# A change to a kernel

A Trainium2 kernel in raw Bass. Each change is traced through the code before it is run; then its result is given, and at the end why.

## The inputs

From the reference program:

~~~python
kernel_name = 'mk_adaln_ffn_d1_seqx_r2_2e9d1d'
~~~

The reference program's inputs, by name, type and shape:

~~~text
x: float32 [8, 512, 2048]
itok_B_0_23: int32 [8]
L0_cond_W: float32 [2048, 2048]
L0_cond_b: float32 [2048]
L0_cond_lora_As: float32 [32, 2048, 16]
L0_cond_lora_Bs: float32 [32, 16, 2048]
L0_ffn_route_w: float32 [8, 2048]
L0_ffn_A: float32 [8, 16, 2048]
L0_ffn_Bw: float32 [8, 2048, 16]
~~~

## The kernel

This version passes the check below. Lines that stand in the diff are not repeated here, as marked.

~~~python
from contextlib import ExitStack
import concourse.bass as bass
from concourse import mybir
ALU = mybir.AluOpType
ACT = mybir.ActivationFunctionType
AX_X = mybir.AxisListType.X
F32 = mybir.dt.float32
F32R = mybir.dt.float32r
I32 = mybir.dt.int32
P = 128
GROUP = 32
NGROUPS = P // GROUP
def adaln_ffn(nc, xT, slot_of, W, PT, bias, loraA, loraB, BwT, outT):
    NB, NQ, _, PC, T = xT.shape
    C = NQ * PC
    NP2 = C // 2
    NWB, NWH, _, WO, WI = W.shape
    E = 8
    R = 16
    ER = E * R
# ... lines 21 to 29 stand in the diff
    SRING = 4
    NWP = NWB * NWH
    PT_PARTS = [(0, 2), (2, 4), (4, 8), (8, 12), (12, 16)]
    NPT = len(PT_PARTS)
    OPEN = NWB // 2
    ORDER = [(blk, part) for part in range(NWH) for blk in range(OPEN)] + [
        (blk, part) for blk in range(OPEN, NWB) for part in range(NWH)]
    DONE = [max(n for n in range(NWP) if ORDER[n][0] == blk) + 1 for blk in range(NWB)]
    NPIECES = NB * NQ
    assert ER == P and WI == 2 * P and NWB == NP2 and NB * R == P and BIAS_ROW < GROUP
    ctx = ExitStack()
    with ctx:
        def sb(name, shape, dt=F32, scope=ctx):
            return scope.enter_context(nc.sbuf_tensor(name, shape, dt))
        def psum(name, shape):
            return ctx.enter_context(nc.psum_tensor(name, shape, F32))
        def sem(name):
            return ctx.enter_context(nc.semaphore(name))
        phase1 = ExitStack()
        w_ring = sb("w_ring", [P, WRING, WO, WI], F32, phase1)
        phase1.close()
        x_hi = sb("x_hi", [P, SRING, 2, T], F32R)
        x_lo = sb("x_lo", [P, SRING, 2, T], F32R)
        assert WRING == 2 * SRING and WO * WI == 2 * T
# ... lines 54 to 78 stand in the diff
        m_lo = sb("m_lo", [P, C, ER], F32R)
        ext = [sb(f"ext{i}", [P, C, GROUP]) for i in range(2)]
# ... lines 81 to 107 stand in the diff
        d_w = [sem(f"d_w{i}") for i in range(WRING)]
# ... lines 109 to 122 stand in the diff
        def x_landed(eng, k):
            eng.wait_ge(d_x[k % XRING], 16 * (k // XRING + 1))
        def x_pair(u, j):
# ... lines 126 to 138 stand in the diff
            if blk == 3:
                return [(bank_r, 6, 1), (bank_l, 7, 1)]
            return [(bank_out[blk % 2], 2 * blk, 2)]
        M_LOTS = [sum(len(w_banks(b)) for b in range(blk + 1)) for blk in range(NWB)]
        def out_banks(u, j):
            nt = UNITS[u][2]
            if nt == T:
                return bank_out[j % 2][:, :, :]
            return bank_out[j // 2 % 2][:, j % 2, :].rearrange("p (i t) -> p i t", i=2)
        def pairs_added(u, j):
            if UNITS[u][2] == T:
                return NP2 * u + j - 1
            if UNITS[u - 1][2] == T and j < 4:
                return NP2 * u - 1 + j // 2
            return NP2 * u + j - 3
        block = ctx.enter_context(nc.Block())
        @block.sync
        def _(sp):
            def load_w(n):
                if n >= WRING:
                    sp.wait_ge(t_w, n - WRING + 1)
                blk, part = ORDER[n]
                if n == 0:
                    sp.dma_start(w_ring[:, 0, 0:WO // 2, :], W[blk, part, :, 0:WO // 2, :]).then_inc(d_w_first, 16)
                    sp.dma_start(w_ring[:, 0, WO // 2:WO, :], W[blk, part, :, WO // 2:WO, :]).then_inc(d_w[0], 16)
                else:
                    sp.dma_start(w_ring[:, n % WRING, :, :], W[blk, part]).then_inc(d_w[n % WRING], 16)
            def load_x(k):
                slot = k % XRING
# ... lines 168 to 174 stand in the diff
                sp.wait_ge(v_out, (k + 1) * (PC // 2))
                sp.dma_start(outT[k // NQ, k % NQ], x_ring[:, k % XRING, :, :]).then_inc(d_out[k % XRING], 16)
            for n in range(NWP):
                load_w(n)
                if n in (1, 3, 5):
                    k = 2 + n // 2
                    c0, c1 = PT_PARTS[k]
                    sp.dma_start(pt[:, c0:c1, :], PT[:, c0:c1, :]).then_inc(d_pt[k], 16)
                if n == 7:
                    sp.dma_start(bias_sb[:, :], bias).then_inc(d_bias, 16)
                if n == BW_AT:
                    sp.dma_start(bw_raw, BwT).then_inc(d_bw, 16)
                if n >= NWP - 4 * NQ and n % 4 == 3:
                    load_x((n - NWP + 4 * NQ) // 4)
            for k in range(NQ, XRING):
                load_x(k)
            LAG = 2
            LAST = NPIECES - NQ
            for k in range(LAST):
                store(k)
                if k >= LAG and k - LAG + XRING < NPIECES:
                    load_x(k - LAG + XRING)
            for u in range(NB - 1, NU):
                b, t0, nt = UNITS[u]
                for j in range(NP2):
                    sp.wait_ge(v_out, NP2 * u + j + 1)
                    q, c = 2 * j // PC, 2 * j % PC
                    sp.dma_start(outT[b, q, :, c:c + 2, t0:t0 + nt], x_pair(u, j)).then_inc(d_last, 16)
            for s in range(XRING):
                sp.wait_ge(d_out[s], 16 * len(range(s, LAST, XRING)))
# ... lines 205 to 230 stand in the diff
                if u == 2:
                    pool.wait_ge(d_la, 16 * (NB - 2))
# ... lines 233 to 254 stand in the diff
                c0, c1 = PT_PARTS[k]
                act.dma_start(pt[:, c0:c1, :], PT[:, c0:c1, :]).then_inc(d_pt[k], 16)
            act.dma_start(slots[:, :], slot_of).then_inc(d_slots, 16)
            act.wait_ge(d_slots, 16)
            slot = [act.value_load(slots[0:1, b:b + 1], min_val=0, max_val=NSLOTS - 1) for b in range(NB)]
            def load_a(b0, b1):
                for b in range(b0, b1):
                    act.dma_start(la[:, b, :, :].rearrange("p c r -> p (c r)"),
                                  loraA[bass.ds(slot[b], 1), :, :].rearrange("s p n -> p (s n)")).then_inc(
                                      d_la0 if b < 2 else d_la, 16)
            def copy(out, in_, done):
                act.activation(out, in_, ACT.Copy).then_inc(done, 1)
            def m_block(n):
                act.wait_ge(t_w, DONE[n])
                for bank, c, k in w_banks(n):
                    sums = bank[:, :, 0:PN] if k == 2 else bank[:, 0:PN].unsqueeze(1)
                    copy(m_hi[:, c:c + k, :], sums[:, :, E:PN], a_m)
# ... lines 272 to 292 stand in the diff
                m_block(n)
            def split_hi(u, j):
                b, _, nt = UNITS[u]
                g = NP2 * u + j
                if u == 0 and j < SRING:
                    act.wait_ge(t_w, NWP - WRING + j + 1)
                elif g >= SRING:
                    act.wait_ge(t_main, g - SRING + 1)
                x_landed(act, NQ * b + 2 * j // PC)
                copy(x_hi[:, g % SRING, :, 0:nt], x_pair(u, j), a_xhi)
            for j in range(SRING):
# ... lines 304 to 336 stand in the diff
                dve.tensor_tensor(out, a, b, ALU.subtract).then_inc(done, 1)
            def m_block(n):
                for i, (bank, c, k) in enumerate(w_banks(n)):
                    sums = bank[:, :, 0:PN] if k == 2 else bank[:, 0:PN].unsqueeze(1)
                    dve.wait_ge(a_m, 3 * (M_LOTS[n] - len(w_banks(n)) + i + 1))
                    sub(m_lo[:, c:c + k, :], sums[:, :, E:PN], m_hi[:, c:c + k, :], v_m)
            dve.memset(warm[:, :], 0.0).then_inc(v_warm, 1)
            dve.wait_ge(d_bias, 16)
            for c in range(C):
                for k in range(NPT):
                    if c == PT_PARTS[k][0]:
                        dve.wait_ge(d_pt[k], 16)
                if c == 0:
                    dve.tensor_scalar(pb_sum[0][:, :], pt[:, 0, :], bias_sb[:, 0:1], None, ALU.mult).then_inc(v_pb, 1)
                else:
                    dve.wait_ge(v_pb, c)
# ... lines 353 to 371 stand in the diff
                m_block(n)
            def split_lo(u, j):
                nt = UNITS[u][2]
                g = NP2 * u + j
                if u == 0 and j < SRING:
                    dve.wait_ge(t_w, NWP - SRING + j + 1)
                elif g >= SRING:
# ... lines 379 to 430 stand in the diff
                dve.tensor_tensor(x, out_banks(u, j), x, ALU.add).then_inc(v_out, 1)
            dve.wait_ge(g_const, CONSTS)
            for j in range(SRING):
# ... lines 434 to 449 stand in the diff
                weigh_lo(u)
                if u >= 1:
                    for j in range(NP2 - HELD[u] + 1, NP2):
                        add_x(u - 1, j)
            for j in range(NP2):
                add_x(NU - 1, j)
        @block.tensor
        def _(pe):
            mm = pe.matmul
            def w_piece(n):
                blk, part = ORDER[n]
                if part == 0 and blk >= OPEN:
                    pe.wait_ge(v_m, M_LOTS[blk - OPEN if blk < OPEN + 2 else blk - 2])
                halves = ((0, WO // 2), (WO // 2, WO)) if n == 0 else ((0, WO),)
                for o0, o1 in halves:
                    if o1 == WO:
                        pe.wait_ge(d_w[n % WRING], 16 * (n // WRING + 1))
                    else:
                        pe.wait_ge(d_w_first, 16)
                    for i in range(2):
                        bank = w_banks(blk)[i][0][:, 0:PN] if len(w_banks(blk)) == 2 else w_banks(blk)[0][0][:, i, 0:PN]
                        for o in range(o0, o1):
                            k = part * WO + o
                            for p in range(NPT):
                                if blk == 0 and i == 0 and k == PT_PARTS[p][0]:
                                    pe.wait_ge(d_pt[p], 16)
                            last = mm(bank, w_ring[:, n % WRING, o, i * P:(i + 1) * P],
                                      pt[:, k, :], start=(k == 0), stop=(k == C - 1))
                last.then_inc(t_w, 1)
            pe.wait_ge(v_warm, 1)
            for _ in range(WARM_UP):
                mm(bank_h[:, :], warm[:, 0:P], warm[:, :], start=True, stop=True)
            for n in range(BP_AT):
                w_piece(n)
            pe.wait_ge(g_lb, 1)
            pe.wait_ge(v_m, M_LOTS[OPEN - 1])
            for c in range(C):
                last = mm(bank_l[:, 0:PN], lb_cols[:, c, :, :].rearrange("p b r -> p (b r)"), pt[:, c, :],
                          start=(c == 0), stop=(c == C - 1))
# ... lines 489 to 505 stand in the diff
                if u == 0 and j < 2:
                    pe.wait_ge(v_m, M_LOTS[-1])
                else:
                    pe.wait_ge(v_out, pairs_added(u, j))
                if u == 0 and j == 0:
                    pe.wait_ge(v_bw, 1)
                if j == 0:
                    pe.wait_ge(v_whlo, u + 1)
                hi, lo = wh_hi[u % 2][:, 0:nt], wh_lo[u % 2][:, 0:nt]
                for i in range(2):
                    o = slice((2 * j + i) * P, (2 * j + i + 1) * P)
                    out = out_banks(u, j)[:, i, :]
                    mm(out, bw_hi[:, o], hi, start=True, stop=False)
# ... lines 519 to 529 stand in the diff
                        if c % PC == 0:
                            x_landed(pe, NQ * b + c // PC)
                        if u == 0 and c % 2 == 0:
                            pe.wait_ge(a_m, 3 * M_LOTS[c // 2])
                        last = mm(bank_e[g * GROUP:(g + 1) * GROUP, 0:nt], ext[u % 2][:, c, :], x_pair(u, c // 2)[:, c % 2, :],
# ... lines 535 to 541 stand in the diff
                for j in range(NP2):
                    g = NP2 * u + j
                    pe.wait_ge(v_xlo, g + 1)
                    for i in range(2):
                        c = 2 * j + i
                        hi, lo = x_hi[:, g % SRING, i, 0:nt], x_lo[:, g % SRING, i, 0:nt]
                        mm(h, m_hi[:, c, :], hi, start=(c == 0), stop=False)
                        mm(h, m_hi[:, c, :], lo, start=False, stop=False)
                        last = mm(h, m_lo[:, c, :], hi, start=False, stop=(c == C - 1))
                    last.then_inc(t_main, 1)
                    if j == LOG_AT:
# ... lines 553 to 569 stand in the diff
            for j in range(NP2):
                out_pair(NU - 1, j)
def kernel(x, itok_B_0_23, L0_cond_W, L0_cond_b, L0_cond_lora_As, L0_cond_lora_Bs, L0_ffn_route_w, L0_ffn_A, L0_ffn_Bw):
    import numpy as np
    import concourse.bacc as bacc
    from concourse.bass_utils import run_bass_kernel_spmd
    x, slot_of, W, bias, loraA, loraB, route_w, A, Bw = (np.asarray(a) for a in (
        x, itok_B_0_23, L0_cond_W, L0_cond_b, L0_cond_lora_As, L0_cond_lora_Bs, L0_ffn_route_w, L0_ffn_A, L0_ffn_Bw))
    nb, t, d = x.shape
    dout, din = W.shape
    nslots, _, r = loraA.shape
    e = route_w.shape[0]
    c, pc, wblock, wo = d // P, 4, 2 * P, 4
    arrays = {
        "xT": x.reshape(nb, t, c // pc, pc, P).transpose(0, 2, 4, 3, 1),
        "slot_of": slot_of.reshape(1, nb),
        "W": W.reshape(dout // (wo * P), wo, P, din // wblock, wblock).transpose(3, 0, 2, 1, 4),
        "PT": np.concatenate([route_w, A.reshape(e * r, dout)]).reshape(e * r + e, dout // P, P).transpose(2, 1, 0),
        "bias": bias.reshape(dout // P, P).T,
        "loraA": loraA.reshape(nslots, c, P, r).transpose(0, 2, 1, 3).reshape(nslots, P, c * r),
        "loraB": loraB.reshape(nslots, r, dout // P, P).transpose(0, 3, 2, 1).reshape(nslots, P, dout // P * r),
        "BwT": Bw.transpose(0, 2, 1).reshape(e * r, dout),
    }
    arrays = {name: np.ascontiguousarray(a) for name, a in arrays.items()}
    nc = bacc.Bacc("TRN2", target_bir_lowering=False, num_devices=1)
    ins = [nc.dram_tensor(name, a.shape, mybir.dt.from_np(a.dtype), kind="ExternalInput").ap() for name, a in arrays.items()]
    outT = nc.dram_tensor("outT", arrays["xT"].shape, F32, kind="ExternalOutput").ap()
    adaln_ffn(nc, *ins, outT)
    got = run_bass_kernel_spmd(nc, [arrays], core_ids=[0]).results[0]["outT"]
    return np.ascontiguousarray(got.transpose(0, 4, 1, 3, 2).reshape(nb, t, d))
~~~

## The check

Each version is built for the chip and then run in the instruction-level simulator with its race detector on. The run must end, and the outputs must be finite and agree with the reference within bounds. A version can fail by a data race, a semaphore race, a deadlock, NaN or inf, wrong values, a read of memory that it has not written, or a refusal by the build. The simulator fills memory that was never written with NaN and refuses most reads of bytes that still belong to an earlier tile.

## Change 1, to the kernel above

~~~diff
--- before.py
+++ after.py
@@ -21,9 +21,7 @@
     PN = ER + E
     SCALING = 32 / R
     NSLOTS = loraA.shape[0]
-    TQ = T // P
     BIAS_ROW = E + R
-    BLK = T // GROUP
     STACK = 3 * GROUP
     XRING = 12
     WRING = 8
@@ -54,25 +52,25 @@
         x_ring = sb("x_ring", [P, XRING, PC, T])
         lb = x_ring[:, 8, :, :].rearrange("p c t -> p (c t)").rearrange("p (b c r) -> p b c r", b=NB, c=C)
         bw_raw = x_ring[:, 9, :, :].rearrange("p c t -> p (c t)")
-        place = x_ring[:, 10, 0:2, :].rearrange("p c t -> p (c t)").rearrange("p (b g j) -> p b g j", b=NB, g=NGROUPS)
         lb_cols = x_ring[:, 11, :, :].rearrange("p c t -> p (c t)").rearrange("p (c b r) -> p c b r", b=NB, c=C)
-        EARLY = range(8, 12)
+        EARLY = (8, 9, 11)
         phase1 = ExitStack()
         pt = sb("pt", [P, C, PN], F32, phase1)
-        g_a = sb("g_a", [P, NB, PN], F32, phase1)
+        g_a = sb("g_a", [GROUP, NB, PN], F32, phase1)
         bp = sb("bp", [P, PN], F32, phase1)
-        gz = sb("gz", [P, PN], F32, phase1)
+        pb = sb("pb", [1, PN], F32, phase1)
         warm = sb("warm", [P, T], mybir.dt.bfloat16, phase1)
-        z_route = sb("z_route", [P, PN], F32, phase1)
-        to_bias_row = sb("to_bias_row", [P, NGROUPS, GROUP], F32, phase1)
-        spread0 = sb("spread0", [P, E, R], F32, phase1)
+        ones = sb("ones", [P, 1], F32, phase1)
+        beats0 = sb("beats0", [P, E, R], F32, phase1)
         phase1.close()
-        e_part = sb("e_part", [GROUP, NGROUPS, T])
-        logt = sb("logt", [GROUP, BLK, GROUP])
+        e_top = sb("e_top", [2 * GROUP, T])
+        e_two = sb("e_two", [2 * GROUP, T])
+        e_odd = sb("e_odd", [GROUP, T])
+        e_sum = sb("e_sum", [GROUP, T])
         wh_hi = [sb(f"wh_hi{i}", [P, T], F32R) for i in range(2)]
         wh_lo = [sb(f"wh_lo{i}", [P, T], F32R) for i in range(2)]
-        h_sb = sb("h_sb", [P, T])
-        assert C * PN + NB * PN + 3 * PN + 2 * P + T // 2 <= 10 * T, "the second lot covers the first"
+        wh = sb("wh", [P, T])
+        assert C * PN + NB * PN + 2 * PN + P + 1 + T // 2 <= 9 * T, "the second lot covers the first"
         pb_sum = [sb(f"pb_sum{i}", [P, PN]) for i in range(2)]
         bias_sb = sb("bias_sb", [P, C])
         m_hi = sb("m_hi", [P, C, ER], F32R)
@@ -81,27 +79,22 @@
         la = sb("la", [P, NB, C, R])
         bw_hi = sb("bw_hi", [P, C * P], F32R)
         bw_lo = sb("bw_lo", [P, C * P], F32R)
-        g_st = sb("g_st", [P, NB, PN], F32R)
-        e_bias = sb("e_bias", [GROUP, 1])
+        g_st = sb("g_st", [STACK, NB, 3, ER], F32R)
+        g_h, g_own, g_rival = g_a[:, :, E:PN], g_a[:, :, 0:E].unsqueeze(3).broadcast_to([GROUP, NB, E, R]), (
+            g_a[:, :, 0:E].unsqueeze(2).broadcast_to([GROUP, NB, R, E]))
+        G_PARTS = ((0, g_h, lambda ap: ap), (1, g_own, lambda ap: ap.rearrange("p b (e r) -> p b e r", e=E)),
+                   (2, g_rival, lambda ap: ap.rearrange("p b (r e) -> p b r e", e=E)))
+        e_bias = sb("e_bias", [2 * GROUP, 1])
         e_st = sb("e_st", [STACK, T], F32R)
         slots = sb("slots", [1, NB], I32)
-        prefer = sb("prefer", [GROUP, E])
-        top = sb("top", [GROUP, BLK])
-        top_split = sb("top_split", [GROUP, BLK, 2], F32R)
-        is_top = sb("is_top", [GROUP, BLK, E])
-        score = sb("score", [GROUP, BLK, E])
-        best = sb("best", [GROUP, BLK])
-        one_hot = sb("one_hot", [GROUP, BLK, E])
-        spread = sb("spread", [P, ER], F32R)
-        w_tok = sb("w_tok", [GROUP, BLK, GROUP])
-        w_rows = sb("w_rows", [GROUP, T])
-        w_er = sb("w_er", [P, T], F32R)
+        beats = sb("beats", [P, ER], F32R)
+        all_beaten = sb("all_beaten", [P, 1])
+        ahead = sb("ahead", [P, T], F32R)
         bank_e = psum("bank_e", [P, T])
         bank_h = psum("bank_h", [P, T])
         bank_r = psum("bank_r", [P, T])
         bank_l = psum("bank_l", [P, T])
         bank_out = [psum(f"bank_out{i}", [P, 2, T]) for i in range(2)]
-        g_banks = [(bank_e, 0, 3), (bank_h, 3, 6), (bank_r, 6, NB)]
         d_slots, d_bias, d_bw, d_lb, d_la0, d_la = (sem(n) for n in ("d_slots", "d_bias", "d_bw", "d_lb", "d_la0", "d_la"))
         d_pt = [sem(f"d_pt{i}") for i in range(NPT)]
         d_w_first = sem("d_w_first")
@@ -109,14 +102,15 @@
         d_x = [sem(f"d_x{i}") for i in range(XRING)]
         d_out = [sem(f"d_out{i}") for i in range(XRING)]
         d_last = sem("d_last")
+        d_g = sem("d_g")
         g_zero, g_const, g_lb, g_ext = sem("g_zero"), sem("g_const"), sem("g_lb"), sem("g_ext")
-        g_sum = sem("g_sum")
-        t_pb, t_bp, t_g, t_w = (sem(n) for n in ("t_pb", "t_bp", "t_g", "t_w"))
-        t_ext, t_main, t_log, t_stack, t_route, t_out = (sem(n) for n in ("t_ext", "t_main", "t_log", "t_stack", "t_route", "t_out"))
-        a_spread, a_bp, a_ghi, a_bw, a_m = (sem(n) for n in ("a_spread", "a_bp", "a_ghi", "a_bw", "a_m"))
-        a_xhi, a_e, a_ehi, a_w, a_h, a_wh = (sem(n) for n in ("a_xhi", "a_e", "a_ehi", "a_w", "a_h", "a_wh"))
-        v_warm, v_pb, v_gz, v_g, v_glo, v_elo, v_bw, v_m, v_xlo, v_top, v_route, v_wh, v_whlo, v_out = (
-            sem(n) for n in ("v_warm", "v_pb", "v_gz", "v_g", "v_glo", "v_elo", "v_bw", "v_m", "v_xlo", "v_top", "v_route", "v_wh", "v_whlo", "v_out"))
+        t_pb, t_bp, t_w = (sem(n) for n in ("t_pb", "t_bp", "t_w"))
+        t_ext, t_main, t_log, t_rival, t_stack, t_count, t_out = (
+            sem(n) for n in ("t_ext", "t_main", "t_log", "t_rival", "t_stack", "t_count", "t_out"))
+        a_beats, a_bp, a_ghi, a_bw, a_m = (sem(n) for n in ("a_beats", "a_bp", "a_ghi", "a_bw", "a_m"))
+        a_xhi, a_top, a_odd, a_ehi, a_log, a_wh = (sem(n) for n in ("a_xhi", "a_top", "a_odd", "a_ehi", "a_log", "a_wh"))
+        v_warm, v_pb, v_glo, v_bw, v_m, v_xlo, v_two, v_sum, v_elo, v_ahead, v_w, v_wh, v_whlo, v_out = (
+            sem(n) for n in ("v_warm", "v_pb", "v_glo", "v_bw", "v_m", "v_xlo", "v_two", "v_sum", "v_elo", "v_ahead", "v_w", "v_wh", "v_whlo", "v_out"))
         UNITS = [(b, 0, T) for b in range(NB - 1)] + [(NB - 1, t, T // 2) for t in (0, T // 2)]
         NU = len(UNITS)
         HELD = [2] * (NU - 1) + [3]
@@ -126,13 +120,12 @@
             b, t0, nt = UNITS[u]
             k = NQ * b + 2 * j // PC
             return x_ring[:, k % XRING, 2 * j % PC:2 * j % PC + 2, t0:t0 + nt]
-        CONSTS = E + 1 + 1 + NGROUPS + 1 + 2
         WARM_UP = 6
         BW_AT = 19
-        BP_AT, G_AT = 20, 24
-        EHI_AT, ELO_AT, LOG_AT, W_AT = 5, 1, 4, 3
-        SUMS = 3
-        TOPS = 9
+        BP_AT = 20
+        TWO_AT, ODD_AT, SUM_AT, EHI_AT, ELO_AT = 0, 0, 1, 1, 2
+        LOG_AT, AHEAD_AT, COUNT_AT, W_AT = 4, 5, 6, 7
+        CONSTS = 1 + (2 + E - 1) + 1 + (E - 1) + 1
         def w_banks(blk):
             if blk == 2:
                 return [(bank_e, 4, 1), (bank_h, 5, 1)]
@@ -168,7 +161,7 @@
                 if k >= XRING:
                     sp.wait_ge(d_out[slot], 16 * (k // XRING))
                 elif slot in EARLY:
-                    sp.wait_ge(t_g, len(g_banks))
+                    sp.wait_ge(t_bp, 1)
                     sp.wait_ge(v_bw, 1)
                 sp.dma_start(x_ring[:, slot, :, :], xT[k // NQ, k % NQ]).then_inc(d_x[slot], 16)
             def store(k):
@@ -205,26 +198,28 @@
             sp.wait_ge(d_last, 16 * NP2 * (NU - NB + 1))
         @block.gpsimd
         def _(pool):
-            zeroed = (place, to_bias_row[:, :, :], z_route[:, :], e_bias[:, :], spread0[:, :, :], w_tok[:, :, :], w_er[:, :].bitcast(F32),
-                      ext[0][:, :, :], ext[1][:, :, :])
+            zeroed = (e_bias[:, :], g_a[:, :, :], ext[0][:, :, :], ext[1][:, :, :])
             for t in zeroed:
                 pool.memset(t, 0.0).then_inc(g_zero, 1)
-            for e in range(E):
-                pool.memset(prefer[:, e:e + 1], float(E - e)).then_inc(g_const, 1)
-            pool.wait_ge(g_zero, len(zeroed))
-            pool.memset(to_bias_row[:, :, BIAS_ROW:BIAS_ROW + 1], 1.0).then_inc(g_const, 1)
-            def where_zero(ap, value, base, pattern):
-                pool.affine_select(out=ap, in_=ap, compare_op=ALU.not_equal, fill=value, base=base,
-                                   pattern=pattern, channel_multiplier=1).then_inc(g_const, 1)
-            where_zero(place[:, :, :, E:E + R], SCALING, 0, [[-R, NB], [0, NGROUPS], [-1, R]])
-            where_zero(e_bias[:, :], 1.0, -BIAS_ROW, [[0, 1]])
-            for g in range(NGROUPS):
-                if g:
-                    pool.wait_ge(g_const, E + 3 + g)
-                where_zero(z_route[:, 0:E], 1.0, -GROUP * g, [[-1, E]])
-            where_zero(spread0[:, :, :], 1.0, 0, [[-1, E], [0, R]])
-            pool.wait_ge(g_const, CONSTS - 1)
-            where_zero(spread0[:, :, :], 1.0, -E, [[-1, E], [0, R]])
+            pool.memset(ones[:, :], 1.0).then_inc(g_const, 1)
+            pool.memset(beats0[:, :, :], 1.0).then_inc(g_zero, 1)
+            pool.memset(all_beaten[:, :], -0.5).then_inc(g_zero, 1)
+            pool.wait_ge(g_zero, len(zeroed) + 2)
+            def select(ap, keep, value, base, pattern, channel=1):
+                pool.affine_select(out=ap, in_=ap, compare_op=keep, fill=value, base=base,
+                                   pattern=pattern, channel_multiplier=channel).then_inc(g_const, 1)
+            select(e_bias[:, :], ALU.not_equal, 1.0, -BIAS_ROW, [[0, 1]])
+            select(g_a[:, :, 0:E], ALU.not_equal, 1.0, 0, [[0, NB], [-1, E]])
+            select(beats0[:, :, :], ALU.is_ge, 0.0, 0, [[-R, E], [0, R]])
+            pool.wait_ge(g_const, 4)
+            select(beats0[:, :, :], ALU.is_ge, 0.0, -1, [[R + 1, E], [0, R]], -1)
+            for e in range(1, E):
+                pool.wait_ge(g_const, 4 + e)
+                select(beats0[:, 0:e, :], ALU.not_equal, -1.0, -R * e, [[-1, e], [0, R]])
+            for e in range(1, E):
+                if e >= 2:
+                    pool.wait_ge(g_const, 4 + E + e - 1)
+                select(all_beaten[:, :], ALU.is_ge, e - 0.5, R * e - 1, [[0, 1]], -1)
             pool.wait_ge(d_lb, 16 * NB)
             pool.tensor_copy(lb_cols, lb.rearrange("p b c r -> p c b r")).then_inc(g_lb, 1)
             def load_ext(u):
@@ -233,22 +228,9 @@
                 if u >= 2:
                     pool.wait_ge(t_ext, u - 1)
                 pool.tensor_copy(ext[u % 2][:, :, E:E + R], la[:, UNITS[u][0], :, :]).then_inc(g_ext, 1)
-            def add_groups(u):
-                nt = UNITS[u][2]
-                part = e_part[:, :, 0:nt]
-                pool.wait_ge(a_e, NGROUPS * u + 2)
-                pool.tensor_tensor(part[:, 0, :], part[:, 0, :], part[:, 1, :], ALU.add).then_inc(g_sum, 1)
-                pool.wait_ge(a_e, NGROUPS * u + 4)
-                pool.tensor_tensor(part[:, 2, :], part[:, 2, :], part[:, 3, :], ALU.add).then_inc(g_sum, 1)
-                pool.wait_ge(g_sum, SUMS * u + 2)
-                pool.tensor_tensor(part[:, 0, :], part[:, 0, :], part[:, 2, :], ALU.add).then_inc(g_sum, 1)
             pool.wait_ge(d_la0, 16 * 2)
-            load_ext(0)
-            load_ext(1)
             for u in range(NU):
-                add_groups(u)
-                if u + 2 < NU:
-                    load_ext(u + 2)
+                load_ext(u)
         @block.scalar
         def _(act):
             for k in range(2):
@@ -272,21 +254,29 @@
                     for i in range(2):
                         copy(ext[i][:, c:c + k, 0:E], sums[:, :, 0:E], a_m)
             act.wait_ge(g_const, CONSTS)
-            copy(spread[:, :], spread0[:, :, :].rearrange("p e r -> p (e r)"), a_spread)
+            copy(beats[:, :], beats0[:, :, :].rearrange("p e r -> p (e r)"), a_beats)
             for n in range(NWB):
-                if n == 1:
+                if n == 0:
+                    act.wait_ge(t_w, 2)
                     for b in range(NB):
                         act.dma_start(lb[:, b, :, :].rearrange("p c r -> p (c r)"),
                                       loraB[bass.ds(slot[b], 1), :, :].rearrange("s p n -> p (s n)")).then_inc(d_lb, 16)
                     load_a(0, 2)
                 if n == BP_AT // NWH:
                     act.wait_ge(t_bp, 1)
-                    copy(bp[:, :], bank_l[:, 0:PN], a_bp)
-                if n == G_AT // NWH:
+                    act.activation(bp[:, :], bank_l[:, 0:PN], ACT.Copy, scale=float(SCALING)).then_inc(a_bp, 1)
+                    act.wait_ge(t_pb, 1)
+                    copy(pb[:, :], bank_r[0:1, 0:PN], a_bp)
+                    act.wait_ge(a_bp, 2)
+                    for b in range(NB):
+                        act.dma_start(g_a[E:E + R, b, :], bp[b * R:(b + 1) * R, :]).then_inc(d_g, 16)
+                    act.dma_start(g_a[BIAS_ROW:BIAS_ROW + 1, :, :], pb[:, :].unsqueeze(1).broadcast_to([1, NB, PN])).then_inc(d_g, 16)
                     load_a(2, NB)
                 if n == NWB - 1:
-                    act.wait_ge(v_g, len(g_banks))
-                    copy(g_st[:, :, :], g_a[:, :, :], a_ghi)
+                    act.wait_ge(d_g, 16 * (NB + 1))
+                    for k, part, form in G_PARTS:
+                        for i in range(2):
+                            copy(form(g_st[i * GROUP:(i + 1) * GROUP, :, k, :]), part, a_ghi)
                 if n == NWB - 2:
                     act.wait_ge(d_bw, 16)
                     copy(bw_hi[:, :], bw_raw, a_bw)
@@ -304,33 +294,35 @@
                 split_hi(0, j)
             for u, (b, _, nt) in enumerate(UNITS):
                 act.wait_ge(t_ext, u + 1)
-                act.activation(e_part[:, 0, 0:nt], bank_e[0:GROUP, 0:nt], ACT.Identity, bias=e_bias[:, 0:1]).then_inc(a_e, 1)
-                for g in range(1, NGROUPS):
-                    copy(e_part[:, g, 0:nt], bank_e[g * GROUP:(g + 1) * GROUP, 0:nt], a_e)
-                for j in range(SRING, NP2):
-                    split_hi(u, j)
+                if u >= 1:
+                    act.wait_ge(v_two, u)
+                act.activation(e_top[:, 0:nt], bank_e[2 * GROUP:4 * GROUP, 0:nt], ACT.Identity,
+                               bias=e_bias[:, 0:1]).then_inc(a_top, 1)
+                for j in range(NP2):
+                    if j == ODD_AT:
+                        act.wait_ge(v_two, u + 1)
+                        if u >= 1:
+                            act.wait_ge(v_sum, u)
+                        copy(e_odd[:, 0:nt], e_two[GROUP:2 * GROUP, 0:nt], a_odd)
+                    if j < SRING:
+                        split_hi(u, SRING + j)
+                    elif u + 1 < NU:
+                        split_hi(u + 1, j - SRING)
                     if j == EHI_AT:
-                        act.wait_ge(g_sum, SUMS * (u + 1))
+                        act.wait_ge(v_sum, u + 1)
                         if u >= 1:
                             act.wait_ge(t_stack, u)
-                        copy(e_st[0:GROUP, 0:nt], e_part[:, 0, 0:nt], a_ehi)
-                        copy(e_st[2 * GROUP:3 * GROUP, 0:nt], e_part[:, 0, 0:nt], a_ehi)
-                for j in range(SRING):
-                    if j == W_AT:
-                        act.wait_ge(v_route, u + 1)
+                        copy(e_st[0:GROUP, 0:nt], e_sum[:, 0:nt], a_ehi)
+                        copy(e_st[2 * GROUP:3 * GROUP, 0:nt], e_sum[:, 0:nt], a_ehi)
+                    if j == LOG_AT:
+                        act.wait_ge(t_log, u + 1)
                         if u >= 1:
-                            act.wait_ge(t_route, u)
-                        copy(w_er[0:GROUP, 0:nt], w_rows[:, 0:nt], a_w)
-                    if u + 1 < NU:
-                        split_hi(u + 1, j)
-                act.wait_ge(t_main, NP2 * (u + 1))
-                if u >= 1:
-                    act.wait_ge(v_whlo, u)
-                copy(h_sb[:, 0:nt], bank_h[:, 0:nt], a_h)
+                            act.wait_ge(v_whlo, u)
+                        copy(wh[:, 0:nt], bank_l[:, 0:nt], a_log)
                 act.wait_ge(v_wh, u + 1)
                 if u >= 2:
                     act.wait_ge(t_out, NP2 * (u - 1))
-                copy(wh_hi[u % 2][:, 0:nt], h_sb[:, 0:nt], a_wh)
+                copy(wh_hi[u % 2][:, 0:nt], wh[:, 0:nt], a_wh)
         @block.vector
         def _(dve):
             def sub(out, a, b, done):
@@ -353,19 +345,10 @@
                     dve.scalar_tensor_tensor(out=pb_sum[c % 2][:, :], in0=pt[:, c, :], scalar=bias_sb[:, c:c + 1],
                                              in1=pb_sum[(c - 1) % 2][:, :], op0=ALU.mult, op1=ALU.add).then_inc(v_pb, 1)
             for n in range(NWB):
-                if n == G_AT // NWH:
-                    dve.wait_ge(t_pb, 1)
-                    dve.tensor_tensor(gz[:, :], bank_r[:, 0:PN], z_route[:, :], ALU.add).then_inc(v_gz, 1)
-                    dve.wait_ge(v_gz, 1)
-                    for i, (bank, b0, b1) in enumerate(g_banks):
-                        dve.wait_ge(t_g, i + 1)
-                        sums = bank[:, 0:(b1 - b0) * PN].rearrange("p (b n) -> p b n", n=PN)
-                        dve.tensor_tensor(g_a[:, b0:b1, :], sums, gz[:, :].unsqueeze(1).broadcast_to([P, b1 - b0, PN]),
-                                          ALU.add).then_inc(v_g, 1)
                 if n == NWB - 1:
-                    dve.wait_ge(a_ghi, 1)
-                    low = slice(2 * GROUP, 3 * GROUP)
-                    sub(g_st[low, :, :], g_a[low, :, :], g_st[low, :, :], v_glo)
+                    for k, part, form in G_PARTS:
+                        dve.wait_ge(a_ghi, 2 * k + 1)
+                        sub(form(g_st[2 * GROUP:3 * GROUP, :, k, :]), part, form(g_st[0:GROUP, :, k, :]), v_glo)
                 if n == NWB - 2:
                     dve.wait_ge(a_bw, 1)
                     sub(bw_lo[:, :], bw_raw, bw_hi[:, :], v_bw)
@@ -379,52 +362,45 @@
                     dve.wait_ge(t_main, g - SRING + 1)
                 dve.wait_ge(a_xhi, g + 1)
                 sub(x_lo[:, g % SRING, :, 0:nt], x_pair(u, j), x_hi[:, g % SRING, :, 0:nt], v_xlo)
+            def sum_two(u):
+                nt = UNITS[u][2]
+                dve.wait_ge(a_top, u + 1)
+                if u >= 1:
+                    dve.wait_ge(a_odd, u)
+                dve.tensor_tensor(e_two[:, 0:nt], bank_e[0:2 * GROUP, 0:nt], e_top[:, 0:nt], ALU.add).then_inc(v_two, 1)
+            def sum_all(u):
+                nt = UNITS[u][2]
+                dve.wait_ge(a_odd, u + 1)
+                if u >= 1:
+                    dve.wait_ge(a_ehi, 2 * u)
+                dve.tensor_tensor(e_sum[:, 0:nt], e_two[0:GROUP, 0:nt], e_odd[:, 0:nt], ALU.add).then_inc(v_sum, 1)
             def split_e(u):
                 nt = UNITS[u][2]
                 dve.wait_ge(a_ehi, 2 * u + 1)
                 if u >= 1:
                     dve.wait_ge(t_stack, u)
-                sub(e_st[GROUP:2 * GROUP, 0:nt], e_part[:, 0, 0:nt], e_st[0:GROUP, 0:nt], v_elo)
-            def choose(u):
-                nt = UNITS[u][2]
-                k = nt // GROUP
-                over_e = lambda ap: ap.unsqueeze(2).broadcast_to([GROUP, k, E])
-                seen = logt[:, 0:k, 0:E]
-                hi, lo = top_split[:, 0:k, 0], top_split[:, 0:k, 1]
-                dve.wait_ge(t_log, u + 1)
-                n = TOPS * u
-                dve.transpose(logt[:, 0:k, :].rearrange("p k c -> p (k c)"), bank_l[0:GROUP, 0:nt]).then_inc(v_top, 1)
-                dve.wait_ge(v_top, n + 1)
-                dve.tensor_reduce(top[:, 0:k], seen, AX_X, ALU.max).then_inc(v_top, 1)
-                dve.wait_ge(v_top, n + 2)
-                dve.tensor_tensor(is_top[:, 0:k, :], seen, over_e(top[:, 0:k]), ALU.is_ge).then_inc(v_top, 1)
-                dve.tensor_copy(hi, top[:, 0:k]).then_inc(v_top, 1)
-                dve.wait_ge(v_top, n + 3)
-                dve.tensor_tensor(score[:, 0:k, :], is_top[:, 0:k, :], prefer[:, :].unsqueeze(1).broadcast_to([GROUP, k, E]),
-                                  ALU.mult).then_inc(v_top, 1)
-                dve.wait_ge(v_top, n + 4)
-                dve.tensor_tensor(lo, top[:, 0:k], hi, ALU.subtract).then_inc(v_top, 1)
-                dve.wait_ge(v_top, n + 5)
-                dve.tensor_reduce(best[:, 0:k], score[:, 0:k, :], AX_X, ALU.max).then_inc(v_top, 1)
-                dve.wait_ge(v_top, n + 7)
-                dve.tensor_tensor(one_hot[:, 0:k, :], score[:, 0:k, :], over_e(best[:, 0:k]), ALU.is_equal).then_inc(v_top, 1)
-                dve.wait_ge(v_top, n + 8)
-                dve.tensor_tensor(w_tok[:, 0:k, 0:2 * E].rearrange("p k (i e) -> p k i e", e=E),
-                                  one_hot[:, 0:k, :].unsqueeze(2).broadcast_to([GROUP, k, 2, E]),
-                                  top_split[:, 0:k, :].unsqueeze(3).broadcast_to([GROUP, k, 2, E]), ALU.mult).then_inc(v_top, 1)
-                dve.wait_ge(v_top, n + 9)
-                if u >= 1:
-                    dve.wait_ge(a_w, u)
-                dve.transpose(w_rows[:, 0:nt], w_tok[:, 0:k, :].rearrange("p k c -> p (k c)")).then_inc(v_route, 1)
+                sub(e_st[GROUP:2 * GROUP, 0:nt], e_sum[:, 0:nt], e_st[0:GROUP, 0:nt], v_elo)
+            def compare(u):
+                nt = UNITS[u][2]
+                dve.wait_ge(a_log, u + 1)
+                dve.wait_ge(t_rival, u + 1)
+                if u >= 1:
+                    dve.wait_ge(t_count, u)
+                dve.tensor_tensor(ahead[:, 0:nt], wh[:, 0:nt], bank_r[:, 0:nt], ALU.is_gt).then_inc(v_ahead, 1)
+            def weight(u):
+                nt = UNITS[u][2]
+                dve.wait_ge(t_count, u + 1)
+                dve.scalar_tensor_tensor(out=wh[:, 0:nt], in0=bank_r[:, 0:nt], scalar=all_beaten[:, 0:1], in1=wh[:, 0:nt],
+                                         op0=ALU.is_ge, op1=ALU.mult).then_inc(v_w, 1)
             def weigh(u):
                 nt = UNITS[u][2]
-                dve.wait_ge(a_h, u + 1)
-                dve.wait_ge(t_route, u + 1)
-                dve.tensor_tensor(h_sb[:, 0:nt], h_sb[:, 0:nt], bank_r[:, 0:nt], ALU.mult).then_inc(v_wh, 1)
+                dve.wait_ge(t_main, NP2 * (u + 1))
+                dve.wait_ge(v_w, u + 1)
+                dve.tensor_tensor(wh[:, 0:nt], bank_h[:, 0:nt], wh[:, 0:nt], ALU.mult).then_inc(v_wh, 1)
             def weigh_lo(u):
                 nt = UNITS[u][2]
                 dve.wait_ge(a_wh, u + 1)
-                sub(wh_lo[u % 2][:, 0:nt], h_sb[:, 0:nt], wh_hi[u % 2][:, 0:nt], v_whlo)
+                sub(wh_lo[u % 2][:, 0:nt], wh[:, 0:nt], wh_hi[u % 2][:, 0:nt], v_whlo)
             def add_x(u, j):
                 x = x_pair(u, j)
                 dve.wait_ge(t_out, NP2 * u + j + 1)
@@ -434,16 +410,22 @@
                 split_lo(0, j)
             for u in range(NU):
                 for j in range(NP2):
+                    if j == TWO_AT:
+                        sum_two(u)
+                    if j == SUM_AT:
+                        sum_all(u)
+                    if j == ELO_AT:
+                        split_e(u)
+                    if j == AHEAD_AT:
+                        compare(u)
+                    if j == W_AT:
+                        weight(u)
                     if j < SRING:
                         split_lo(u, SRING + j)
                     elif u + 1 < NU:
                         split_lo(u + 1, j - SRING)
                     if u >= 1 and 1 <= j <= NP2 - HELD[u]:
                         add_x(u - 1, j - 1)
-                    if j == ELO_AT:
-                        split_e(u)
-                    if j == LOG_AT:
-                        choose(u)
                 weigh(u)
                 if u >= 1:
                     add_x(u - 1, NP2 - HELD[u])
@@ -489,17 +471,8 @@
             last.then_inc(t_bp, 1)
             pe.wait_ge(v_pb, C)
             pe.wait_ge(g_const, CONSTS)
-            mm(bank_r[:, 0:PN], to_bias_row[:, :, :].rearrange("p g j -> p (g j)"), pb_sum[(C - 1) % 2][:, :],
-               start=True, stop=True).then_inc(t_pb, 1)
-            for n in range(BP_AT, G_AT):
-                w_piece(n)
-            pe.wait_ge(a_bp, 1)
-            pe.wait_ge(v_gz, 1)
-            for bank, b0, b1 in g_banks:
-                for b in range(b0, b1):
-                    last = mm(bank[:, (b - b0) * PN:(b - b0 + 1) * PN], place[:, b, :, :], bp[:, :], start=True, stop=True)
-                last.then_inc(t_g, 1)
-            for n in range(G_AT, NWP):
+            mm(bank_r[0:1, 0:PN], ones[:, :], pb_sum[(C - 1) % 2][:, :], start=True, stop=True).then_inc(t_pb, 1)
+            for n in range(BP_AT, NWP):
                 w_piece(n)
             def out_pair(u, j):
                 nt = UNITS[u][2]
@@ -519,11 +492,14 @@
                     mm(out, bw_hi[:, o], lo, start=False, stop=False)
                     last = mm(out, bw_lo[:, o], hi, start=False, stop=True)
                 last.then_inc(t_out, 1)
-            pe.wait_ge(v_glo, 1)
+            pe.wait_ge(v_glo, 3)
+            pe.wait_ge(a_ghi, 6)
+            pe.wait_ge(a_beats, 1)
             for u, (b, _, nt) in enumerate(UNITS):
                 pe.wait_ge(g_ext, u + 1)
                 if u >= 1:
-                    pe.wait_ge(a_e, NGROUPS * u)
+                    pe.wait_ge(a_top, u)
+                    pe.wait_ge(v_two, u)
                 for r in range(C // NGROUPS):
                     for g in range(NGROUPS):
                         c = r * NGROUPS + g
@@ -535,7 +511,7 @@
                                   start=(r == 0), stop=(r == C // NGROUPS - 1))
                 last.then_inc(t_ext, 1)
                 if u >= 1:
-                    pe.wait_ge(a_h, u)
+                    pe.wait_ge(v_wh, u)
                 else:
                     pe.wait_ge(v_m, M_LOTS[-1])
                 h = bank_h[:, 0:nt]
@@ -553,17 +529,17 @@
                         pe.wait_ge(a_ehi, 2 * (u + 1))
                         pe.wait_ge(v_elo, u + 1)
                         if u >= 1:
-                            pe.wait_ge(v_top, TOPS * (u - 1) + 1)
-                        mm(bank_l[:, 0:nt], g_st[0:STACK, b, 0:P], e_st[:, 0:nt], start=True, stop=True).then_inc(t_log, 1)
-                        mm(h, g_st[0:STACK, b, E:PN], e_st[:, 0:nt], start=False, stop=False).then_inc(t_stack, 1)
+                            pe.wait_ge(a_log, u)
+                            pe.wait_ge(v_w, u)
+                        e_all = e_st[:, 0:nt]
+                        mm(bank_l[:, 0:nt], g_st[:, b, 1, :], e_all, start=True, stop=True).then_inc(t_log, 1)
+                        mm(bank_r[:, 0:nt], g_st[:, b, 2, :], e_all, start=True, stop=True).then_inc(t_rival, 1)
+                        mm(h, g_st[:, b, 0, :], e_all, start=False, stop=False).then_inc(t_stack, 1)
                     if u >= 1 and 1 <= j <= NP2 - HELD[u]:
                         out_pair(u - 1, j - 1)
-                pe.wait_ge(a_w, u + 1)
-                if u >= 1:
-                    pe.wait_ge(v_wh, u)
-                else:
-                    pe.wait_ge(a_spread, 1)
-                mm(bank_r[:, 0:nt], spread[:, :], w_er[:, 0:nt], start=True, stop=True).then_inc(t_route, 1)
+                    if j == COUNT_AT:
+                        pe.wait_ge(v_ahead, u + 1)
+                        mm(bank_r[:, 0:nt], beats[:, :], ahead[:, 0:nt], start=True, stop=True).then_inc(t_count, 1)
                 if u >= 1:
                     for j in range(NP2 - HELD[u], NP2):
                         out_pair(u - 1, j)
~~~

### Trace

1. Hunks in order.
- Constants: `TQ` and `BLK` go.
- Buffers: `place` leaves ring slot 10; `EARLY = (8, 9, 11)`; the first overlay lot holds pt, g_a, bp, pb, warm, ones, beats0, the second e_top, e_two, e_odd, e_sum, wh_hi, wh_lo, wh.
- `g_st` becomes [96, NB, 3, 128]; routing buffers give way to beats, all_beaten, ahead.
- Semaphores and position constants are renamed; `CONSTS` changes.
- sync: early slots wait `t_bp`.
- gpsimd: new masks; group adds go.
- scalar: bp and pb are placed in g_a by DMA; e_top, e_odd, e_sum, wh copies.
- vector: sum_two, sum_all, compare, weight.
- tensor: `ones` matmul; own, rival and count matmuls in bank_l and bank_r.

2. Sizes. WO=4, WI=256, so T=512; C=16, NB=8, PN=136, NP2=8, NU=9. By the assert's count, in floats, the first lot is pt 0–2176, g_a to 3264, bp to 3400, pb to 3536, warm to 3792, ones to 3793, beats0 to 3921; the second is 9·512=4608. The assert holds. Outside the lots, g_st grows by 7936 bytes and ahead and beats add 2560, but the removed routing buffers free about 8480 and the lot shrinks by 2048: no net growth.

3. Does the second lot overwrite live bytes of the first? e_top to e_sum (0–2048) lie on pt. ACT writes e_top after `t_ext`, and PE got there after all its pt reads and after `pe.wait_ge(v_pb, C)`. wh_hi and wh_lo lie on g_a, bp, pb, warm, ones and beats0. PE waits `v_glo` 3, `a_ghi` 6 and `a_beats` 1 before `t_ext`; the DMA reads of bp and pb ended before `d_g` 144, which ACT waits before the g_st copies. `ones` is read by PE before that. Closed.

4. Pool counts. `g_zero`: four memsets plus two, wait 6. `g_const`: ones 1, e_bias, g_a, first beats0 select = 4; second beats0 = 5; e=1..7 wait 5..11 and end at 12; all_beaten e=1 gives 13, e=2 waits 4+8+1=13, and the end is 19. `CONSTS` = 1+9+1+7+1 = 19. Each wait equals the total issued so far, so no other increment can satisfy it, and the in-place selects are ordered.

5. Do the masks choose the top expert? g_own gives column p the logit of p//16, g_rival that of p%8, so ahead[p] is l[p//16] > l[p%8]. In beats0 the first two selects keep 16e ≤ p ≤ 17e−1: +1 in column e for rivals r<e. The loop puts −1 at p=16e+j in columns j<e. Count for j is wins over lower indices minus losses to higher ones; it equals j only for the maximum, ties to the lower index. all_beaten is −0.5 at first, and p ≥ 16e gets e−0.5, so block e holds e−0.5. The `is_ge` is right for e=0, 3 and 7. Its result times the logit is the old one-hot times top.

6. Contents of g_a. Rows 0–7 have the identity in columns 0–7 and zeros from the memset; rows 8–23 receive bp scaled by `SCALING`; row 24 receives pb. ACT waits `g_const` 19 before the DMAs, so memset and select are done. Nine DMAs share `d_g`, and the only wait is for all 144. The Trainium skill's DMA page warns that intermediate values prove nothing about data; only the full sum is used here. Rows 25–31 stay zero. The g_st copies of g_own and g_rival use three free dims, as the old w_tok product did; the lows wait `a_ghi` 1, 3, 5, each the hi copy of that part, and both SBUF inputs start at partition 0.

7. bank_r and bank_l before the units. Block 3 is evacuated before PE passes `v_m` M_LOTS[3]; then bp goes to bank_l and pb to bank_r. ACT reads both at n=5, and PE next writes them at LOG in unit 0, after `a_ghi` 6, which follows those reads on ACT. ACT at n=5 waits `t_pb`, which needs only `v_pb`, `g_const` and prior matmuls; PE meets no wait on block 5. `t_w` 2 at n=0 needs two pieces whose loads do not depend on lb. No cycle.

8. Ring slots. lb (8) is read by Pool before `g_lb`, lb_cols (11) by PE before `t_bp`, bw_raw (9) by ACT and DVE before `v_bw`. `t_bp` plus `v_bw` covers all three; slot 10 has no earlier user now.

9. e sums. ACT reads bank_e 64–127, adding e_bias, 1.0 only at partition 24. DVE reads 0–63 after `a_top`. PE returns after both `a_top` u and `v_two` u. e_two is overwritten for u after `a_odd` u, and after `v_sum` u through ACT's wait ahead of the next `a_top`. e_sum and e_st are freed by `a_ehi` 2u, `t_stack` u, and `v_elo` through PE. For u=0, 1 and 8 these thresholds match one, two and nine passes. The inputs of sum_all and split_e start at partition 0; e_odd is moved there by ACT first.

10. Does the unit pipeline lock? ACT at j=4 runs split_hi(u+1,0), needing `t_main` 8u+5, which PE raises at j=4 before its LOG waits; then it waits `t_log`. PE's LOG needs `a_ehi` (ACT j=1) and `v_elo` (DVE j=2). DVE compare at j=5 needs `a_log`, available then. PE at j=6 runs out_pair(u−1,5), needing `v_out` 8(u−1)+4, met by DVE j=4, then waits `v_ahead` from DVE j=5. DVE add_x(u−1,5) at j=6 needs that out_pair, which precedes the count. weight at j=7 needs `t_count`. split_lo(u+1,3) needs `t_main` 8u+8, whose v_xlo came from DVE j=3. In the last unit no splits for u+1 exist, and HELD 3 only defers pairs. No cycle appears.

11. wh and PSUM reuse. The ACT write of wh waits `v_whlo` u, after `a_wh` and the DVE read. weight rewrites wh after `t_count`, hence after compare; weigh waits `v_w`; wh_hi waits `v_wh`. The count overwrites bank_r after `v_ahead`; the next rival waits `v_w` u and bank_l waits `a_log` u. bank_h restarts after `v_wh` u, and its stack matmul at j=4 keeps start False inside the group. `ahead` is rewritten after `t_count` u.

12. Operands. GpSimd touches only SBUF. Each DVE operation has at most one PSUM tensor. Matmuls write one bank with at most 512 columns. An activation with data at partition 64 and bias at partition 0 is the least familiar form; the Trainium skill does not say it is barred.

13. Weighing: the riskiest new access is the count matmul over bank_r while compare may read it; `pe.wait_ge(v_ahead, u + 1)` closes it. No fault was found, so a pass is forecast, with residual doubt on builder rules and left-out lines.

Verdict before the run: it passes the check (chance of passing: 85 in 100).

### Result

The version passed the check.

## Why change 1 passed

A near version failed with a data race:

~~~text
RaceCondition: Single-core race (core 0)
READ(all_beaten) without proper synchronization with prior op WRITE(all_beaten) which is Pool instruction #24, but this READ is only synchronized with Pool instructions through #23.
Prior Instruction I-320 :  PL TensorScalarAffineSelect out=[dt.float32@all_beaten_set:[[1, 128], [1, 1]]] in=[R[Pool_val_1056964608_321], dt.float32@all_beaten_set:[[1, 128], [1, 1]]] base=15 pattern=[[0, 1]] channel_multiplier=-1 compare_op=AluOpType.is_ge fill_value=nan  update:S[g_const]++1
[cut]
~~~

From that version to this one:

~~~diff
--- before.py
+++ after.py
@@ -219,5 +219,5 @@
             for e in range(1, E):
                 if e >= 2:
-                    pool.wait_ge(g_const, 4 + E + e - 2)
+                    pool.wait_ge(g_const, 4 + E + e - 1)
                 select(all_beaten[:, :], ALU.is_ge, e - 0.5, R * e - 1, [[0, 1]], -1)
             pool.wait_ge(d_lb, 16 * NB)
~~~

Why it holds: the seven in-place selects on `all_beaten` are each held until the one before has completed. `g_const` gains 1 from `ones`, 3 from the first selects, 1 from the second `beats0` select and 7 from the loop over `beats0`, which makes 12. The `e=1` select on `all_beaten` makes 13. The passing line `pool.wait_ge(g_const, 4 + E + e - 1)` gives 13 at `e=2` and 18 at `e=7`, so each wait covers the preceding select. The last select makes 19, which equals `CONSTS` (1+9+1+7+1).

The near version's `- 2` gives 12 at `e=2`. That is met once the `beats0` loop is done, before the `e=1` select on `all_beaten`. Its message names that write: `base=15` is `R * e - 1` for `e=1`, an unsynchronised Pool instruction #24, with the read ordered only through #23.

The deciding rule comes from the message: a Pool read of bytes that an earlier Pool instruction wrote needs a wait or an explicit drain that covers that write. The Trainium skill's GPSIMD page says consecutive Pool instructions are no barrier between cores, though its measured case is a different core's partitions. Both selects here cover all partitions from 0, so that measured case does not settle this pair, and the chip was not run.

The trace in hindsight. Step 4 decided it: it recounts `g_const` through 5, 12 and 13, gives "e=2 waits 4+8+1=13" and ends at 19, which is what the near version's `- 2` breaks. Step 13 named another access, the count matmul over `bank_r`, as the riskiest; the near version shows the `all_beaten` chain was the tight one, and step 4 had closed it. The pass settles, for the simulator only, step 12's doubt about bias at partition 0 with data at partition 64, and step 13's doubt about builder rules and left-out lines.

To carry over. When Pool selects rewrite one buffer in place in a loop, recount the shared semaphore up to each wait and check that the threshold includes the immediately preceding select, since program order on Pool does not stand in for that wait.
